# A change to a kernel

A Trainium2 kernel in raw Bass. Each change is traced through the code before it is run; then its result is given, and at the end why.

## The inputs

From the reference program:

~~~python
kernel_name = 'mk_adj_resnorm_d4_adj_r2_82d9f9'
~~~

The reference program's inputs, by name, type and shape:

~~~text
x: float32 [4096, 64]
adj: float32 [4096, 4096]
L0_gnn_weight: float32 [64, 64]
L0_gnn_bias: float32 [64]
L1_gnn_W1: float32 [64, 64]
L1_gnn_wih1: float32 [192, 64]
L1_gnn_whh1: float32 [192, 64]
L1_gnn_bih1: float32 [192]
L1_gnn_bhh1: float32 [192]
L1_gnn_W2: float32 [64, 64]
L1_gnn_wih2: float32 [192, 64]
L1_gnn_whh2: float32 [192, 64]
L1_gnn_bih2: float32 [192]
L1_gnn_bhh2: float32 [192]
L2_gnn_W: float32 [64, 64]
L3_gnn_W: float32 [64, 128]
~~~

## The kernel

This version passes the check below. Parts that the changes do not touch are left out, as marked.

~~~python
from contextlib import ExitStack
import concourse.bass as bass
from concourse import mybir
N, D = 4096, 64
P = 128
JB = N // P
GC = 512
G = N // GC
B = GC // P
Q = G // 2
JP = JB // 2
NLOAD = 16
MAX_NEIGH = 100
STEP = 128
KEEP = 127 * STEP
CUT = KEEP - MAX_NEIGH * STEP
SCALE = 256.0
GATE = 4096.0
EPS = 1e-5
LAYERS = 5
EARLY = JB - 2 * B
MASKED = (6, 2)
STEPS = []
# ... lines 24 to 28 left out
NS = len(STEPS)
NM = len(MASKED)
ALU = mybir.AluOpType
ACT = mybir.ActivationFunctionType
AX = mybir.AxisListType.X
F32, F16, BF16 = mybir.dt.float32, mybir.dt.float16, mybir.dt.bfloat16
FP8, I16 = mybir.dt.float8e4, mybir.dt.int16
def build(nc, a):
    with ExitStack() as ctx:
        def sb(name, shape, dt=F32):
            return ctx.enter_context(nc.sbuf_tensor(name, shape, dt))
        def ps(name, shape):
            return ctx.enter_context(nc.psum_tensor(name, shape, F32))
        def sem(name):
            return ctx.enter_context(nc.semaphore(name))
# ... lines 44 to 46 left out
        m = work[:, 0:2 * GC].rearrange("p (i c) -> p i c", i=2)
        m16 = work[:, 2 * GC:3 * GC].bitcast(F16).rearrange("p (i c) -> p i c", i=2)
        small = [work[:, 3 * GC + i * B * D:3 * GC + (i + 1) * B * D].rearrange("p (b d) -> p b d", b=B) for i in range(7)]
        wq = work[:, 0:4 * GC].bitcast(I16).rearrange("p (k c) -> p k c", k=B)
        seen = [work[:, (4 + i) * GC:(5 + i) * GC].bitcast(I16) for i in range(2)]
# ... lines 52 to 55 left out
        S = [sb(f"S{i}", [P, JB, 2 * D], F16) for i in range(2)]
# ... lines 57 to 91 left out
        Y = [ps(f"Y{c}", [P, GC]) for c in range(4)]
        both = ps("both", [P, 2, B, 4 * D])
        gates = [both[:, c, :, :] for c in range(2)]
        V = [both[:, 1, 2 * c:2 * c + 2, :].rearrange("p b d -> p (b d)") for c in range(2)]
        def rowsum(odd, half):
            return gates[odd][:, 2 * half, :].rearrange("p (b d) -> p b d", d=D)
# ... lines 98 to 108 left out
        consts_in = sem("consts_in")
        const_ready = sem("const_ready")
        bias_added = sem("bias_added")
        v_done = [sem(f"v_done{c}") for c in range(2)]
        w_ready = [sem(f"w_ready{c}") for c in range(2)]
        v_total = [sem(f"v_total{c}") for c in range(2)]
        dsum_ready = sem("dsum_ready")
        dsum_used = sem("dsum_used")
        dsum_step = sem("dsum_step")
        masked_ready = sem("masked_ready")
        masked_used = sem("masked_used")
        seen_step = sem("seen_step")
        deg_picked = [sem(f"deg_picked{c}") for c in range(2)]
        deg_in = sem("deg_in")
        deg_step = sem("deg_step")
        dinv_pow = sem("dinv_pow")
        dinv_ready = sem("dinv_ready")
        y_done = sem("y_done")
        y_half = sem("y_half")
        m_hi = sem("m_hi")
        m_ready = sem("m_ready")
        y0_out = [sem(f"y0_out{c}") for c in range(2)]
        y_out = sem("y_out")
        combined = sem("combined")
        own_done = sem("own_done")
        opened = sem("opened")
        seeded = sem("seeded")
        sums_read = sem("sums_read")
        rz_ready = sem("rz_ready")
        n_in = sem("n_in")
        n_ready = sem("n_ready")
        chain = sem("chain")
        var_ready = sem("var_ready")
        rstd_ready = sem("rstd_ready")
        rows0_ready = sem("rows0_ready")
        rows_ready = sem("rows_ready")
        xT_in = [sem(f"xT_in{g}") for g in range(G)]
        hi_ready = sem("hi_ready")
        t_ready = sem("t_ready")
        s_ready = sem("s_ready")
        stored = sem("stored")
        UNITS = [[(g * B, B) for g in range(G)] for _ in range(LAYERS)]
        UNITS[-1][-1:] = [(JB - B, B // 2), (JB - B // 2, B // 2)]
        def adj_tile(q, jb, c):
            return adjT[:, q, jb, c * GC:(c + 1) * GC]
        def bank(layer, g):
            return Y[(layer * G + g + 2) % 4] if layer else Y[g % 2]
        TURNS = {1: 16, 2: 32, 4: 48}
        CONSTS = 13
        X_PARTS = [(G - 1, G), (G - 3, G - 1), (0, G - 3)]
        X_PART = {g: i for i, (lo, hi) in enumerate(X_PARTS) for g in range(lo, hi)}
        block = ctx.enter_context(nc.Block())
        @block.sync
        def _(sp):
            for i, (lo, hi) in enumerate(X_PARTS):
                if i == 2:
                    sp.wait_ge(first_tile, 16)
                sp.dma_start(xrow[:, lo * B:hi * B, :], a["xrow"][:, lo * B:hi * B, :]).then_inc(x_in[i], 16)
            sp.wait_ge(load[3], 16)
            sp.dma_start(biases[:, :], a["biases"].to_broadcast([P, 13 * D])).then_inc(biases_in, 16)
            sp.dma_start(w_y[:, :], a["w_y"]).then_inc(w_y_in, 16)
            sp.dma_start(gate_pack, a["w_gates"]).then_inc(gate_in, 16)
            for layer in TURNS:
                for g in range(G):
                    sp.wait_ge(s_ready, layer * G + g + 1)
                    if layer > 1:
                        sp.wait_ge(combined, min(layer, 3) * G - G + g + 1)
                    sp.dma_start_transpose(x16[:, g * GC:(g + 1) * GC].rearrange("p (b r) -> p b r", b=B),
                                           S[layer % 2][:, g * B:(g + 1) * B, :].rearrange("p b d -> p (b d)"))\
                        .then_inc(xT_in[g], 16)
            for u, (b0, nb) in enumerate(UNITS[-1]):
                sp.wait_ge(rows_ready, 3 * G + u + 1)
                sp.dma_start(a["out"][:, b0:b0 + nb, :], xrow[:, b0:b0 + nb, :]).then_inc(stored, 16)
            sp.wait_ge(stored, 16 * len(UNITS[-1]))
        @block.gpsimd
        def _(pool):
            def root(n, blocks):
                pool.wait_ge(var_ready, n + 1)
                nc.gpsimd.tensor_tensor(rstd[:, 0:blocks], stat[:, 2, 0:blocks], mhalf[:, 0:blocks], ALU.pow)\
                    .then_inc(rstd_ready, 1)
            def split_rows(layer, g):
                blk = slice(g * B, (g + 1) * B)
                pool.wait_ge(rows_ready, (layer - 1) * G + g + 1)
                scale = dinvS[:, blk] if layer == 2 else scaleb[:, 0:B]
                pool.wait_ge(s_ready, (layer + 1) * G + g)
                rows = hrow if layer == 1 else xrow
                nc.gpsimd.tensor_tensor(ts[:, :, :], rows[:, blk, :], scale[:, :, None].to_broadcast([P, B, D]), ALU.mult)\
                    .then_inc(t_ready, 1)
                pool.wait_ge(t_ready, (layer - 1) * G + g + 1)
                pool.wait_ge(hi_ready, (layer - 1) * G + g + 1)
                s = S[(layer + 1) % 2][:, blk, :]
                nc.gpsimd.tensor_tensor(s[:, :, D:2 * D], ts[:, :, :], s[:, :, 0:D], ALU.subtract).then_inc(s_ready, 1)
            for q in range(Q):
                for n in range(JP):
                    i = q * JP + n
                    if i >= NLOAD:
                        pool.wait_ge(load[i % NLOAD], 16 * (i // NLOAD))
                    jp = JP - 1 - n
                    if i == 0:
                        for half, landed in ((1, first_tile), (0, load[0])):
                            pool.dma_start(adjT[:, q, 2 * jp + half, :], a["adjT"][q, jp][:, 2 * GC * half:2 * GC * (half + 1)])\
                                .then_inc(landed, 16)
                    else:
                        pool.dma_start(adjT[:, q, 2 * jp:2 * jp + 2, :], a["adjT"][q, jp]).then_inc(load[i % NLOAD], 16)
                    if i == 2 * NLOAD - 2:
                        pool.wait_ge(const_ready, CONSTS)
                        pool.wait_ge(biases_in, 16)
                        pool.wait_ge(s_ready, G)
                        nc.gpsimd.tensor_tensor(xrow[:, :, :], xrow[:, :, :],
                                                bias0[:, None, :].to_broadcast([P, JB, D]), ALU.add).then_inc(bias_added, 1)
                    if q >= 2 and n == 5:
                        root(q - 2, 2 * B)
            root(Q - 2, 2 * B)
            root(Q - 1, 2 * B)
            pool.wait_ge(deg_step, 1)
            nc.gpsimd.tensor_tensor(dinv[:, :], deg1[:, :], mhalf[:, :], ALU.pow).then_inc(dinv_pow, 1)
            for g in range(G):
                split_rows(1, g)
            pool.wait_ge(dinv_ready, 2)
            for layer in (2, 3, 4):
                for g, (_, nb) in enumerate(UNITS[layer]):
                    n = Q + (layer - 2) * G + g
                    root(n, nb)
                    if layer == 2 and g < G - 1:
                        pool.wait_ge(rstd_ready, n + 1)
                        nc.gpsimd.tensor_tensor(xrow[:, g * B:(g + 1) * B, :], zc[:, :, :],
                                                rstd[:, 0:B, None].to_broadcast([P, B, D]), ALU.mult).then_inc(rows_ready, 1)
                    if layer < 4:
                        split_rows(layer, g)
        @block.scalar
        def _(act):
            act.dma_start(consts[:, 0:P], a["consts"][:, 0:P]).then_inc(tri_in, 16)
            act.dma_start(consts[:, P:3 * P], a["consts"][:, P:3 * P]).then_inc(consts_in, 16)
            def take_y(layer, g):
                e = layer * G + g
                act.wait_ge(y_done, e + 1)
                if layer == 0:
                    if g >= 2:
                        act.wait_ge(combined, g - 1)
                    nc.scalar.activation(yT[:, 0, :], Y[0][:, :], ACT.Copy).then_inc(y0_out[0], 1)
                    return
                nb = UNITS[layer][g][1]
                if layer in (1, 2):
                    if e < G + 2:
                        act.wait_ge(combined, e - 1)
                    else:
                        act.wait_ge(y_out, e - G - 1)
                    nc.scalar.activation(yT[D:P, e % 2, :], bank(layer, g)[0:D, :], ACT.Copy, scale=1.0 / SCALE).then_inc(y_half, 1)
                else:
                    act.wait_ge(combined, e - 1)
                    nc.scalar.activation(yT[:, e % 2, 0:nb * P], bank(layer, g)[:, 0:nb * P], ACT.Copy).then_inc(y_out, 1)
            def hi_of_m(layer, g):
                e = layer * G + g
                act.wait_ge(y_out, e - G + 1)
                if e >= G + 2:
                    act.wait_ge(combined, e - 1)
                nc.scalar.activation(m16[D:P, e % 2, :], m[D:P, e % 2, :], ACT.Copy).then_inc(m_hi, 1)
            def hi_of_rows(layer, g):
                blk = slice(g * B, (g + 1) * B)
                hi = S[(layer + 1) % 2][:, blk, 0:D]
                if layer == 2:
                    act.wait_ge(t_ready, G + g + 1)
                    nc.scalar.activation(hi, ts[:, :, :], ACT.Copy).then_inc(hi_ready, 1)
                else:
                    act.wait_ge(rows_ready, (layer - 1) * G + g + 1)
                    rows = hrow if layer == 1 else xrow
                    nc.scalar.activation(hi, rows[:, blk, :], ACT.Copy, scale=SCALE).then_inc(hi_ready, 1)
            for q in range(Q):
                tiles = 0
                for s, (kind, at) in enumerate(STEPS):
                    for c in range(2):
                        act.wait_ge(v_done[c], q * NS + s + 1)
                        if kind == "quad":
                            e = q * NM + MASKED.index(at)
                            if e >= 2:
                                act.wait_ge(masked_ready, B * (e - 1))
                            nc.scalar.activation(seen[e % 2][:, c * GC:(c + 1) * GC], V[c][:, :], ACT.Relu, bias=keep[:, 0:1])\
                                .then_inc(w_ready[c], 1)
                        else:
                            nc.scalar.activation(wgt[:, c, tiles % 2, :], V[c][:, :], ACT.Relu).then_inc(w_ready[c], 1)
                    tiles += kind == "tile"
                take_y(0, 2 * q)
            def seed(layer, g):
                e = (layer - 1) * G + g
                if layer == 1 and g < 2:
                    act.wait_ge(opened, g + 1)
                    act.wait_ge(gate_const, 4)
                else:
                    act.wait_ge(n_in, e - 1)
                nc.scalar.activation(gates[g % 2][:, :, :], gbias[:, layer - 1, None, :].to_broadcast([P, B, 4 * D]), ACT.Copy)\
                    .then_inc(seeded, 1)
            def gate(layer, g):
                e = layer * G + g
                act.wait_ge(combined, e + 1)
                if e > G + 1:
                    act.wait_ge(rows_ready, e - G - 1)
                nc.scalar.activation(rz[g % 2], gates[g % 2][:, :, D:3 * D], ACT.Sigmoid, scale=1.0 / GATE)\
                    .then_inc(rz_ready, 1)
            def new(layer, g):
                act.wait_ge(n_in, (layer - 1) * G + g + 1)
                nc.scalar.activation(nn[:, :, :], t2[:, :, :], ACT.Tanh).then_inc(n_ready, 1)
            for layer in range(1, LAYERS):
                units = len(UNITS[layer])
                if layer == 1:
                    seed(1, 0)
                    seed(1, 1)
                take_y(layer, 0)
                if layer in (1, 2):
                    hi_of_m(layer, 0)
                else:
                    take_y(layer, 1)
                for g in range(units):
                    if layer in (1, 2):
                        if g < G - 1:
                            take_y(layer, g + 1)
                        gate(layer, g)
                        if g < G - 1:
                            hi_of_m(layer, g + 1)
                        new(layer, g)
                        if g < G - 2:
                            seed(layer, g + 2)
                        elif layer == 1:
                            seed(2, g + 2 - G)
                        if g >= 2:
                            hi_of_rows(layer, g - 1)
                    if layer >= 3 and 1 <= g < units - 1:
                        take_y(layer, g + 1)
                    if layer in (1, 2) and g == 1:
                        hi_of_rows(layer, 0)
                    if layer == 3:
                        hi_of_rows(layer, g)
                if layer in (1, 2):
                    hi_of_rows(layer, G - 1)
        @block.vector
        def _(dve):
            steps, last = [0], [0, 0]
            def did(ins):
                steps[0] += 1
                ins.then_inc(chain, 1)
            def after():
                dve.wait_ge(chain, steps[0])
            def both_halves(step, signal=None):
                for h in range(2):
                    if last[h] > 0:
                        dve.wait_ge(chain, last[h])
                    ins = step(h)
                    if h == 1 and signal is not None:
                        ins.then_inc(signal, 1)
                    else:
                        did(ins)
                        last[h] = steps[0]
            def halves(blocks):
                return [slice(h * blocks // 2, (h + 1) * blocks // 2) for h in range(2)]
            def norm(n, z, zc, sq, dst, ready):
                H = halves(z.shape[1])
                size = [P, z.shape[1] // 2, D]
                both_halves(lambda h: nc.vector.tensor_reduce(stat[:, 0, H[h]], z[:, H[h], :], AX, ALU.add))
                both_halves(lambda h: nc.vector.scalar_tensor_tensor(
                    out=zc[:, H[h], :], in0=stat[:, 0, H[h], None].to_broadcast(size), scalar=-1.0 / D,
                    in1=z[:, H[h], :], op0=ALU.mult, op1=ALU.add))
                both_halves(lambda h: nc.vector.tensor_tensor(sq[:, H[h], :], zc[:, H[h], :], zc[:, H[h], :], ALU.mult))
                both_halves(lambda h: nc.vector.tensor_reduce(stat[:, 1, H[h]], sq[:, H[h], :], AX, ALU.add))
                both_halves(lambda h: nc.vector.tensor_scalar(stat[:, 2, H[h]], stat[:, 1, H[h]], 1.0 / D, EPS,
                                                              ALU.mult, ALU.add), var_ready)
                if dst is None:
                    return
                dve.wait_ge(rstd_ready, n + 1)
                blocks = z.shape[1]
                nc.vector.tensor_tensor(dst, zc, rstd[:, 0:blocks, None].to_broadcast([P, blocks, D]), ALU.mult)\
                    .then_inc(ready, 1)
            def take_y(layer, g):
                e = layer * G + g
                if layer == 0:
                    dve.wait_ge(y_done, e + 1)
                    if g >= 2:
                        dve.wait_ge(combined, g - 1)
                    nc.vector.tensor_copy(yT[:, 1, :], Y[1][:, :]).then_inc(y0_out[1], 1)
                else:
                    dve.wait_ge(y_half, e - G + 1)
                    nc.vector.scalar_tensor_tensor(out=m[D:P, e % 2, :], in0=bank(layer, g)[D:P, :], scalar=1.0 / SCALE,
                                                   in1=yT[D:P, e % 2, :], op0=ALU.mult, op1=ALU.add).then_inc(y_out, 1)
            def m_lo(e):
                dve.wait_ge(m_hi, e - G + 1)
                nc.vector.tensor_tensor(m16[0:D, e % 2, :], m[D:P, e % 2, :], m16[D:P, e % 2, :], ALU.subtract)\
                    .then_inc(m_ready, 1)
            def rows0_out(q):
                dve.wait_ge(rstd_ready, q + 1)
                nc.vector.tensor_tensor(xrow[:, 2 * q * B:(2 * q + 2) * B, :], wide[1],
                                        rstd[:, :, None].to_broadcast([P, 2 * B, D]), ALU.mult).then_inc(rows0_ready, 1)
            def rows0(q, out=True):
                pair = xrow[:, 2 * q * B:(2 * q + 2) * B, :]
                if q == 0:
                    dve.wait_ge(bias_added, 1)
                dve.wait_ge(combined, 2 * q + 2)
                both_halves(lambda h: nc.vector.tensor_tensor(wide[0][:, h * B:(h + 1) * B, :], rowsum(0, h),
                                                              pair[:, h * B:(h + 1) * B, :], ALU.add))
                norm(q, wide[0], wide[1], wide[2], pair if out else None, rows0_ready)
            def pick_degree(q, c):
                dve.wait_ge(v_total[c], q + 1)
                if q >= 1:
                    dve.wait_ge(deg_in, 2 * q)
                nc.vector.tensor_tensor(picked[c], V[c][:, :].rearrange("p (b c) -> p b c", c=P),
                                        identity[:, None, :].to_broadcast([P, B, P]), ALU.mult)\
                    .then_inc(deg_picked[c], 1)
            def sum_degree(q):
                for c in range(2):
                    e = 2 * q + c
                    dve.wait_ge(deg_picked[c], q + 1)
                    nc.vector.tensor_reduce(degsum[:, e * B:(e + 1) * B], picked[c], AX, ALU.add).then_inc(deg_in, 1)
            def split_rows0(q):
                blk = slice(2 * q * B, (2 * q + 2) * B)
                dve.wait_ge(rows0_ready, q + 1)
                did(nc.vector.tensor_scalar(S[1][:, blk, 0:D], xrow[:, blk, :], SCALE, None, ALU.mult))
                after()
                nc.vector.scalar_tensor_tensor(out=S[1][:, blk, D:2 * D], in0=xrow[:, blk, :], scalar=SCALE,
                                               in1=S[1][:, blk, 0:D], op0=ALU.mult, op1=ALU.subtract).then_inc(s_ready, 2)
            def sum_quad(q, quad):
                e = q * NM + MASKED.index(quad)
                i = q * JP + 2 * (G - 1 - quad)
                a4 = [adjT[:, q, quad * B + k, :] for k in range(B)]
                if e >= 1:
                    dve.wait_ge(dsum_used, e)
                dve.wait_ge(load[i % NLOAD], 16 * (i // NLOAD + 1))
                nc.vector.tensor_tensor(dsum[0], a4[3], a4[2], ALU.add, saturate=False).then_inc(dsum_step, 1)
                i += 1
                dve.wait_ge(load[i % NLOAD], 16 * (i // NLOAD + 1))
                nc.vector.tensor_tensor(dsum[1], a4[1], a4[0], ALU.add, saturate=False).then_inc(dsum_step, 1)
                dve.wait_ge(dsum_step, 2 * e + 2)
                nc.vector.tensor_tensor(dsum[0], dsum[0], dsum[1], ALU.add, saturate=False).then_inc(dsum_ready, 1)
            def mask_quad(q, quad):
                e = q * NM + MASKED.index(quad)
                s = STEPS.index(("quad", quad))
                p0, a4 = seen[e % 2], [adjT[:, q, quad * B + k, :] for k in range(B)]
                def weights(k, seen_now):
                    if e >= 1:
                        dve.wait_ge(masked_used, B * (e - 1) + B - k)
                    nc.vector.scalar_tensor_tensor(out=wq[:, k, :], in0=seen_now, scalar=0.0, in1=a4[k], op0=ALU.max, op1=ALU.mult)\
                        .then_inc(masked_ready, 1)
                def pass_tile(k, seen_now, out):
                    nc.vector.scalar_tensor_tensor(out=out, in0=a4[k], scalar=-float(STEP), in1=seen_now, op0=ALU.mult, op1=ALU.add)\
                        .then_inc(seen_step, 1)
                for c in range(2):
                    dve.wait_ge(w_ready[c], q * NS + s + 1)
                if e >= 1:
                    dve.wait_ge(masked_ready, B * e)
                pass_tile(3, p0, seen2)
                weights(3, p0)
                dve.wait_ge(seen_step, 3 * e + 1)
                dve.wait_ge(masked_ready, B * e + 1)
                pass_tile(2, seen2, p0)
                weights(2, seen2)
                dve.wait_ge(seen_step, 3 * e + 2)
                dve.wait_ge(masked_ready, B * e + 2)
                pass_tile(1, p0, seen2)
                weights(1, p0)
                dve.wait_ge(seen_step, 3 * e + 3)
                weights(0, seen2)
            nc.vector.memset(cutw[:, :], -float(CUT) / P).then_inc(const_ready, 1)
            nc.vector.memset(ones[:, :], 1.0).then_inc(const_ready, 1)
            dve.wait_ge(tri_in, 16)
            nc.vector.tensor_copy(tri[:, :], consts[:, 0:P]).then_inc(const_ready, 1)
            dve.wait_ge(consts_in, 16)
            nc.vector.tensor_copy(fix[:, :], consts[:, P:2 * P]).then_inc(const_ready, 1)
            for g in range(G - 1, -1, -1):
                blk = slice(g * B, (g + 1) * B)
                dve.wait_ge(x_in[X_PART[g]], 16)
                did(nc.vector.tensor_scalar(S[0][:, blk, 0:D], xrow[:, blk, :], SCALE, None, ALU.mult))
                after()
                nc.vector.scalar_tensor_tensor(out=S[0][:, blk, D:2 * D], in0=xrow[:, blk, :], scalar=SCALE,
                                               in1=S[0][:, blk, 0:D], op0=ALU.mult, op1=ALU.subtract).then_inc(s_ready, 1)
                if g == G - 1:
                    nc.vector.memset(mhalf[:, :], -0.5).then_inc(const_ready, 1)
                    nc.vector.memset(scaleb[:, :], SCALE).then_inc(const_ready, 1)
                    nc.vector.tensor_copy(eye8[:, :], consts[:, 2 * P:3 * P], saturate=False).then_inc(const_ready, 1)
                    nc.vector.memset(keep[:, :], float(KEEP)).then_inc(const_ready, 1)
                    nc.vector.scalar_tensor_tensor(out=tri_sum[:, :], in0=identity, scalar=-float(KEEP), in1=consts[:, 0:P],
                                                   op0=ALU.mult, op1=ALU.add).then_inc(const_ready, 1)
                    nc.vector.scalar_tensor_tensor(out=fix_sum[:, :], in0=identity, scalar=float(KEEP), in1=consts[:, P:2 * P],
                                                   op0=ALU.mult, op1=ALU.add).then_inc(const_ready, 1)
            sum_quad(0, MASKED[0])
            mask_quad(0, MASKED[0])
            dve.wait_ge(w_y_in, 16)
            nc.vector.tensor_scalar(w_y[:, 0:2 * D], w_y[:, 0:2 * D], 1.0 / SCALE, None, ALU.mult).then_inc(const_ready, 1)
            did(nc.vector.tensor_scalar(w_a16[:, 0, :], w_y[:, 2 * D:3 * D], SCALE, None, ALU.mult))
            after()
            nc.vector.scalar_tensor_tensor(out=w_a16[:, 1, :], in0=w_y[:, 2 * D:3 * D], scalar=SCALE, in1=w_a16[:, 0, :],
                                           op0=ALU.mult, op1=ALU.subtract).then_inc(const_ready, 1)
            nc.vector.tensor_scalar(w_y[:, 3 * D:4 * D], w_y[:, 3 * D:4 * D], 2.0 ** (127 - MAX_NEIGH) / SCALE, None,
                                    ALU.mult).then_inc(const_ready, 1)
            dve.wait_ge(gate_in, 16)
            did(nc.vector.tensor_scalar(wx16[:, :, 0, :], w_h, GATE / SCALE, None, ALU.mult))
            after()
            nc.vector.scalar_tensor_tensor(out=wx16[:, :, 1, :], in0=w_h, scalar=GATE / SCALE, in1=wx16[:, :, 0, :],
                                           op0=ALU.mult, op1=ALU.subtract).then_inc(gate_const, 1)
            dve.wait_ge(biases_in, 16)
            nc.vector.tensor_tensor(gbias[:, :, D:3 * D], gbias[:, :, D:3 * D], brz, ALU.add).then_inc(gate_const, 1)
            dve.wait_ge(gate_const, 2)
            nc.vector.tensor_scalar(gbias[:, :, :], gbias[:, :, :], GATE, None, ALU.mult).then_inc(gate_const, 1)
            dve.wait_ge(gate_const, 3)
            for q in range(Q):
                if q >= 1:
                    sum_quad(q, MASKED[0])
                    rows0(q - 1, False)
                    mask_quad(q, MASKED[0])
                    rows0_out(q - 1)
                    split_rows0(q - 1)
                for quad in MASKED[1:]:
                    sum_quad(q, quad)
                    mask_quad(q, quad)
                pick_degree(q, 0)
                pick_degree(q, 1)
                take_y(0, 2 * q + 1)
                if q == 0:
                    dve.wait_ge(gate_prod, 2)
                    prod = gates[0][:, 0:4:2, 0:3 * D]
                    did(nc.vector.tensor_scalar(wm16[:, :, 0, :], prod, GATE, None, ALU.mult))
                    after()
                    nc.vector.scalar_tensor_tensor(out=wm16[:, :, 1, :], in0=prod, scalar=GATE, in1=wm16[:, :, 0, :],
                                                   op0=ALU.mult, op1=ALU.subtract).then_inc(gate_const, 1)
                if q < Q - 1:
                    sum_degree(q)
            rows0(Q - 1)
            split_rows0(Q - 1)
            def degrees():
                sum_degree(Q - 1)
                dve.wait_ge(deg_in, G)
                nc.vector.tensor_scalar(deg1[:, :], degsum[:, :], -1.0 / STEP, 1.0 - CUT / STEP, ALU.mult, ALU.add)\
                    .then_inc(deg_step, 1)
                dve.wait_ge(deg_step, 1)
                nc.vector.reciprocal(rdeg[:, :], deg1[:, :]).then_inc(dinv_ready, 1)
            def gated(layer, g, old):
                e = layer * G + g
                if g == 0:
                    take_y(layer, 0)
                    m_lo(e)
                if g < G - 1:
                    take_y(layer, g + 1)
                dve.wait_ge(rz_ready, e - G + 1)
                H = halves(B)
                gate_sums, rz_of = gates[g % 2], rz[g % 2]
                both_halves(lambda h: nc.vector.scalar_tensor_tensor(
                    out=t1[:, H[h], :], in0=gate_sums[:, H[h], 0:D], scalar=1.0 / GATE, in1=rz_of[:, H[h], 0:D],
                    op0=ALU.mult, op1=ALU.mult))
                both_halves(lambda h: nc.vector.scalar_tensor_tensor(
                    out=t2[:, H[h], :], in0=gate_sums[:, H[h], 3 * D:4 * D], scalar=1.0 / GATE, in1=t1[:, H[h], :],
                    op0=ALU.mult, op1=ALU.add), n_in)
                if g < G - 1:
                    m_lo(e + 1)
                dve.wait_ge(n_ready, e - G + 1)
                both_halves(lambda h: nc.vector.tensor_tensor(t1[:, H[h], :], old[:, H[h], :], nn[:, H[h], :], ALU.subtract))
                both_halves(lambda h: nc.vector.tensor_tensor(t2[:, H[h], :], t1[:, H[h], :], rz_of[:, H[h], D:2 * D], ALU.mult))
                both_halves(lambda h: nc.vector.tensor_tensor(z[:, H[h], :], t2[:, H[h], :], nn[:, H[h], :], ALU.add))
            degrees()
            for layer in range(1, LAYERS):
                if layer == 2:
                    dve.wait_ge(dinv_pow, 1)
                    nc.vector.tensor_scalar(dinvS[:, :], dinv[:, :], SCALE, None, ALU.mult).then_inc(dinv_ready, 1)
                    dve.wait_ge(dinv_ready, 2)
                for g, (b0, nb) in enumerate(UNITS[layer]):
                    e = layer * G + g
                    blk, H = slice(b0, b0 + nb), halves(nb)
                    if layer == 1:
                        gated(1, g, xrow[:, blk, :])
                        both_halves(lambda h: nc.vector.tensor_scalar(hrow[:, b0 + 2 * h:b0 + 2 * h + 2, :], z[:, H[h], :], 0.0,
                                                                      None, ALU.max), rows_ready)
                        continue
                    if layer == 2:
                        gated(2, g, hrow[:, blk, :])
                        both_halves(lambda h: nc.vector.scalar_tensor_tensor(
                            out=z[:, H[h], :], in0=z[:, H[h], :], scalar=0.0, in1=xrow[:, blk, :][:, H[h], :],
                            op0=ALU.max, op1=ALU.add))
                    if layer == 3:
                        dve.wait_ge(combined, e + 1)
                        both_halves(lambda h: nc.vector.tensor_tensor(
                            t2[:, H[h], :], rowsum(g % 2, 0)[:, H[h], :],
                            dinv[:, blk][:, H[h], None].to_broadcast([P, nb // 2, D]), ALU.mult), sums_read)
                        dve.wait_ge(sums_read, g + 1)
                        both_halves(lambda h: nc.vector.tensor_tensor(z[:, H[h], :], t2[:, H[h], :], xrow[:, blk, :][:, H[h], :],
                                                                      ALU.add))
                    if layer == 4:
                        dve.wait_ge(own_done, g + 1)
                        both_halves(lambda h: nc.vector.scalar_tensor_tensor(
                            out=t1[:, H[h], :], in0=rowsum(g % 2, 1)[:, H[h], :], scalar=SCALE ** -2,
                            in1=xrow[:, blk, :][:, H[h], :], op0=ALU.mult, op1=ALU.add))
                        dve.wait_ge(combined, e + 1)
                        both_halves(lambda h: nc.vector.tensor_tensor(
                            t2[:, H[h], :], rowsum(g % 2, 0)[:, H[h], :],
                            rdeg[:, blk][:, H[h], None].to_broadcast([P, nb // 2, D]), ALU.mult), sums_read)
                        dve.wait_ge(sums_read, G + g + 1)
                        both_halves(lambda h: nc.vector.tensor_tensor(z[:, H[h], :], t1[:, H[h], :], t2[:, H[h], :], ALU.add))
                    if layer == 2 and g >= 1:
                        dve.wait_ge(rows_ready, G + g)
                    norm(Q + (layer - 2) * G + g, z[:, 0:nb, :], zc[:, 0:nb, :], sq[:, 0:nb, :],
                         None if layer == 2 and g < G - 1 else xrow[:, blk, :], rows_ready)
        @block.tensor
        def _(pe):
            def combine(layer, g):
                e = layer * G + g
                if layer in (1, 2):
                    pe.wait_ge(seeded, e - G + 1)
                elif layer == 3 and g < 2:
                    pe.wait_ge(n_in, 2 * G - 1 + g)
                elif layer >= 3:
                    pe.wait_ge(sums_read, e - 3 * G - 1)
                b0, nb = UNITS[layer][g]
                if layer in TURNS:
                    pe.wait_ge(xT_in[min(g, G - 1)], TURNS[layer])
                if layer == 4:
                    for b in range(nb):
                        for part in range(2):
                            c0 = (b0 + b) * P
                            mm = nc.tensor.matmul(rowsum(g % 2, 1)[:, b, :], x16[:, c0:c0 + P], w_a16[:, part, :],
                                                  start=(part == 0), stop=(part == 1))
                    mm.then_inc(own_done, 1)
                if layer == 0:
                    pe.wait_ge(y0_out[g % 2], g // 2 + 1)
                    if g >= 2:
                        pe.wait_ge(rows0_ready, g // 2)
                elif layer in (1, 2):
                    pe.wait_ge(m_ready, e - G + 1)
                else:
                    pe.wait_ge(y_out, e - G + 1)
                for b in range(nb):
                    c0 = (b0 + b) * P
                    y = yT[:, g % 2, b * P:(b + 1) * P]
                    if layer == 0:
                        mm = nc.tensor.matmul(rowsum(0, g % 2)[:, b, :], y, w_y[:, 3 * D:4 * D], start=True, stop=True)
                    if layer in (1, 2):
                        l, to = layer - 1, gates[g % 2][:, b, :]
                        for part in range(2):
                            nc.tensor.matmul(to[:, 0:3 * D], x16[:, c0:c0 + P], wx16[:, l, part, :], start=False,
                                             stop=True, skip_group_check=True)
                        for part in range(2):
                            mm = nc.tensor.matmul(to[:, D:4 * D], m16[:, g % 2, b * P:(b + 1) * P], wm16[:, l, part, :],
                                                  start=False, stop=True, skip_group_check=True)
                    if layer == 3:
# ... lines 645 to 648 left out
            TILES = [jb for kind, jb in STEPS if kind == "tile"]
            def weigh(q, jb, c):
                if jb == JB - 1 and q >= 1:
                    pe.wait_ge(y0_out[c], q)
                if q == 0 and jb % B == B - 1:
                    pe.wait_ge(s_ready, G - jb // B)
                mm = nc.tensor.matmul(Y[c][:, :], S[0][:, jb, :], wgt[:, c, TILES.index(jb) % 2, :].bitcast(BF16),
                                      start=(jb == JB - 1), stop=(jb == 0), skip_group_check=True)
                if jb == 0:
                    mm.then_inc(y_done, 1)
            def weigh_masked(q, quad, k, c):
                e = q * NM + MASKED.index(quad)
                if c == 0:
                    pe.wait_ge(masked_ready, B * e + B - k)
                    if q == 0 and k == B - 1:
                        pe.wait_ge(s_ready, G - quad)
                mm = nc.tensor.matmul(Y[c][:, :], S[0][:, quad * B + k, :], wq[:, k, c * GC:(c + 1) * GC].bitcast(BF16),
                                      start=False, stop=False, skip_group_check=True)
                if c == 1:
                    mm.then_inc(masked_used, 1)
            def count(q, c, s, which, stop=False):
# ... lines 670 to 678 left out
                mm = nc.tensor.matmul(V[c][:, :], (tri_sum, fix_sum)[which][:, :], dsum[0][:, c * GC:(c + 1) * GC],
                                      start=False, stop=stop, skip_group_check=True)
                if which == 1 and c == 1:
                    mm.then_inc(dsum_used, 1)
                return mm
# ... lines 684 to 687 left out
            FILL = {17: (0, 1), 18: (2, 3, 4), 19: (5, 6), 20: (7,), 21: (8,), 22: (9, 10), 23: (11, 12), 24: (13, 14), 25: (15,)}
            MASKED_AT = {10: ((6, 3, 0),), 11: ((6, 3, 1),), 12: ((6, 2, 0),), 13: ((6, 2, 1),), 14: ((6, 1, 0), (6, 1, 1)), 15: ((6, 0, 0),), 16: ((6, 0, 1),), 20: ((2, 3, 0),), 21: ((2, 3, 1),), 22: ((2, 2, 0), (2, 2, 1)), 23: ((2, 1, 0),), 24: ((2, 1, 1),), 25: ((2, 0, 0), (2, 0, 1))}
            def slot(q, s):
                if q >= 1 and s == 3:
                    if q == 1:
                        pe.wait_ge(const_ready, CONSTS)
                        pe.wait_ge(gate_const, 4)
                    combine(0, 2 * q - 2)
                    combine(0, 2 * q - 1)
                for quad, k, c in MASKED_AT.get(s, ()):
                    weigh_masked(q, quad, k, c)
                for u in FILL.get(s, ()) if q >= 1 else ():
                    jb = (q - 1) * 2 * B + u // 2
                    product(1, u % 2, jb, jb + 1)
            def layer0():
                for q in range(Q):
                    for s, (kind, at) in enumerate(STEPS):
                        if q == 0 and s == 0:
                            pe.wait_ge(first_tile, 16)
                        elif q == 0 and s == 1:
                            pe.wait_ge(load[0], 16)
                        elif kind == "tile" and at % 2 == 1:
                            i = q * JP + (JB - 1 - at) // 2
                            pe.wait_ge(load[i % NLOAD], 16 * (i // NLOAD + 1))
                        for c in range(2):
# ... lines 713 to 717 left out
                            else:
                                if q == 0 and s == 1:
                                    pe.wait_ge(const_ready, 4)
                                pe.wait_ge(w_ready[c], q * NS + s)
                                count(q, c, s - 1, 1)
                            count(q, c, s, 0).then_inc(v_done[c], 1)
                            if s >= 1 and STEPS[s - 1][0] == "tile":
                                weigh(q, STEPS[s - 1][1], c)
                        slot(q, s)
# ... lines 727 to 735 left out
            def product(layer, g, first, last):
                if first == last:
                    return
                if first == 0:
                    if layer == 1 and 2 <= g < 4:
                        pe.wait_ge(y0_out[g - 2], Q)
                    elif layer > 1 or g >= 4:
                        pe.wait_ge(y_out, (layer - 1) * G + g - 3)
                b0, nb = UNITS[layer][g]
                q, c0 = b0 // (2 * B), b0 % (2 * B) * P
                cols = adjT[:, q, :, c0:c0 + nb * P]
                for jb in range(first, last):
                    if g < 4 and jb % B == 0:
                        pe.wait_ge(s_ready, layer * G + jb // B + 1)
                    mm = nc.tensor.matmul(bank(layer, g)[:, 0:nb * P], S[layer % 2][:, jb, :], cols[:, jb, :],
                                          start=(jb == 0), stop=(jb == JB - 1), skip_group_check=True)
# ... lines 752 to 757 left out
            def open_gates():
                pe.wait_ge(rows0_ready, Q)
                for half in range(2):
                    mm = nc.tensor.matmul(gates[0][:, 2 * half:2 * half + 2, :].rearrange("p b d -> p (b d)"), cutw[:, :],
                                          ones[:, :], start=True, stop=True)
                mm.then_inc(opened, 1)
                pe.wait_ge(deg_picked[0], Q)
                pe.wait_ge(deg_picked[1], Q)
                for c in range(2):
                    mm = nc.tensor.matmul(V[c][:, :], cutw[:, :], ones[:, :], start=True, stop=True)
                mm.then_inc(opened, 1)
# ... lines 769 to 872 left out
def kernel(x, adj, L0_gnn_weight, L0_gnn_bias, L1_gnn_W1, L1_gnn_wih1, L1_gnn_whh1, L1_gnn_bih1, L1_gnn_bhh1,
# ... lines 874 to 877 left out
    def flat(v):
        return np.ascontiguousarray(v)
    def placed(v, axis, back=False):
        shape = v.shape
        v = v.reshape(*shape[:axis], G, GC, *shape[axis + 1:])
        quads = [np.take(v, quad, axis) for quad in range(G)]
        for quad in MASKED:
            u = quads[quad]
            u = u.reshape(*u.shape[:axis], *((B, P) if back else (P, B)), *u.shape[axis + 1:])
            quads[quad] = np.swapaxes(u, axis, axis + 1).reshape(quads[quad].shape)
        return np.stack(quads, axis).reshape(shape)
# ... lines 889 to 914 left out
    aps = {n: nc.dram_tensor(f"in_{n}", v.shape, mybir.dt.from_np(v.dtype), kind="ExternalInput").ap()
           for n, v in arrays.items()}
    aps["out"] = nc.dram_tensor("out_rows", (P, JB, D), F32, kind="ExternalOutput").ap()
# ... lines 918 to 923 left out
~~~

## The check

Each version is built for the chip and then run in the instruction-level simulator with its race detector on. The run must end, and the outputs must be finite and agree with the reference within bounds. A version can fail by a data race, a semaphore race, a deadlock, NaN or inf, wrong values, a read of memory that it has not written, or a refusal by the build. The simulator fills memory that was never written with NaN and refuses most reads of bytes that still belong to an earlier tile. The race detector takes semaphore waits and drains, with what follows from them, as order. Queue order serves between TensorE's matmuls and transposes, except in the row-tile case below; on another engine it does not order a compute instruction's write after an earlier compute instruction's read, whatever the distance. It also counts as data races, when nothing orders them, two engines on one PSUM bank and 32-partition quadrant, reads included; two matmuls from different row tiles of one tiling mode into one bank and quadrant; and two Pool instructions in which different Q7 cores both read or both write the same 16 partitions, the cores being counted from each operand's start partition. A wait on an engine's compute instruction covers its earlier compute instructions. Most reads of SBUF or PSUM bytes last written under another tensor's name are refused, padding included.

## Change 1, to the kernel above

~~~diff
--- before.py
+++ after.py
@@ -222,12 +222,22 @@
             root(Q - 1, 2 * B)
             pool.wait_ge(deg_step, 1)
             nc.gpsimd.tensor_tensor(dinv[:, :], deg1[:, :], mhalf[:, :], ALU.pow).then_inc(dinv_pow, 1)
+            def m_lo(e):
+                pool.wait_ge(m_hi, e - G + 1)
+                nc.gpsimd.tensor_tensor(m16[0:D, e % 2, :], m[D:P, e % 2, :], m16[D:P, e % 2, :], ALU.subtract)\
+                    .then_inc(m_ready, 1)
+            m_lo(G)
             for g in range(G):
+                if g < G - 1:
+                    m_lo(G + g + 1)
                 split_rows(1, g)
             pool.wait_ge(dinv_ready, 2)
+            m_lo(2 * G)
             for layer in (2, 3, 4):
                 for g, (_, nb) in enumerate(UNITS[layer]):
                     n = Q + (layer - 2) * G + g
+                    if layer == 2 and g < G - 1:
+                        m_lo(2 * G + g + 1)
                     root(n, nb)
                     if layer == 2 and g < G - 1:
                         pool.wait_ge(rstd_ready, n + 1)
@@ -387,10 +397,6 @@
                     dve.wait_ge(y_half, e - G + 1)
                     nc.vector.scalar_tensor_tensor(out=m[D:P, e % 2, :], in0=bank(layer, g)[D:P, :], scalar=1.0 / SCALE,
                                                    in1=yT[D:P, e % 2, :], op0=ALU.mult, op1=ALU.add).then_inc(y_out, 1)
-            def m_lo(e):
-                dve.wait_ge(m_hi, e - G + 1)
-                nc.vector.tensor_tensor(m16[0:D, e % 2, :], m[D:P, e % 2, :], m16[D:P, e % 2, :], ALU.subtract)\
-                    .then_inc(m_ready, 1)
             def rows0_out(q):
                 dve.wait_ge(rstd_ready, q + 1)
                 nc.vector.tensor_tensor(xrow[:, 2 * q * B:(2 * q + 2) * B, :], wide[1],
@@ -540,8 +546,9 @@
                 e = layer * G + g
                 if g == 0:
                     take_y(layer, 0)
-                    m_lo(e)
                 if g < G - 1:
+                    if e >= G + 1:
+                        dve.wait_ge(m_ready, e - G)
                     take_y(layer, g + 1)
                 dve.wait_ge(rz_ready, e - G + 1)
                 H = halves(B)
@@ -552,8 +559,6 @@
                 both_halves(lambda h: nc.vector.scalar_tensor_tensor(
                     out=t2[:, H[h], :], in0=gate_sums[:, H[h], 3 * D:4 * D], scalar=1.0 / GATE, in1=t1[:, H[h], :],
                     op0=ALU.mult, op1=ALU.add), n_in)
-                if g < G - 1:
-                    m_lo(e + 1)
                 dve.wait_ge(n_ready, e - G + 1)
                 both_halves(lambda h: nc.vector.tensor_tensor(t1[:, H[h], :], old[:, H[h], :], nn[:, H[h], :], ALU.subtract))
                 both_halves(lambda h: nc.vector.tensor_tensor(t2[:, H[h], :], t1[:, H[h], :], rz_of[:, H[h], D:2 * D], ALU.mult))
~~~

### Trace

1. The hunks.
- Hunk 1 (Pool): adds `m_lo(e)` on GpSimd. It waits `m_hi >= e - G + 1`, reads `m[D:P, e % 2]` and `m16[D:P, e % 2]`, writes `m16[0:D, e % 2]` and increments `m_ready`. Calls: `m_lo(G)` first, `m_lo(G + g + 1)` before `split_rows(1, g)`, `m_lo(2 * G)` after `dinv_ready >= 2`, and `m_lo(2 * G + g + 1)` before `root(n, nb)` in layer 2.
- Hunk 2 (DVE): removes the DVE `m_lo` with its wait on `m_hi`.
- Hunk 3 (DVE): removes `m_lo(e)` at g = 0 and adds `dve.wait_ge(m_ready, e - G)` for e >= G + 1 before `take_y(layer, g + 1)`.
- Hunk 4 (DVE): removes `m_lo(e + 1)`.
Constants: G = 8, B = 4, D = 64, Q = 4; e runs 8..15 in layer 1 and 16..23 in layer 2.

2. Counts. Pool issues `m_lo` for e = 8, 9..15, 16, 17..23, so after `m_lo(e)` `m_ready` = e − 7. PE waits `m_ready >= e - G + 1` = e − 7, the same value. ACT's `hi_of_m` gives `m_hi` = e − 7, which matches the Pool wait. Each semaphore has one incrementing engine, and 16 increments are made.

3. Operands. All three are in SBUF (`work`). Both inputs start at partition 64 and the output starts at partition 0. The bytes and tensor names are those DVE used before. `m[D:P]` is written by DVE `take_y` and `m16[D:P]` by ACT `hi_of_m`. The latter waits `y_out >= e - 7`, so the `m_hi` wait orders both writers before the read. The Trainium skill does not say whether a Pool `tensor_tensor` may mix fp32 and fp16 inputs or write to another start partition, so a refusal stays a possibility.

4. Deadlock in layer 1? `m_lo(9)` needs `m_hi >= 2`, from `hi_of_m(1, 1)`, issued after `gate(1, 0)`. That needs `combined >= 9`, hence `m_ready >= 1`, from `m_lo(8)`, which is issued earlier on Pool. `m_lo(10)` stands after `split_rows(1, 0)`, which waits `hi_ready >= 1`. ACT issues `hi_of_rows(1, 0)` at the end of trip g = 1, after `gate(1, 1)` (needs `m_lo(9)`, done), `hi_of_m(1, 2)` and `new(1, 1)`. None of these needs `m_ready >= 3`. Middle trip: `split_rows(1, 3)` needs `hi_of_rows(1, 3)` in ACT trip 4, whose `gate(1, 4)` needs `m_lo(12)`, issued in Pool trip 3 before the split. Last: `split_rows(1, 6)` needs ACT trip 7 and `m_lo(15)`, issued in Pool trip 6. The chain advances. PE's order of `product` and `combine` in layer1 and layer2 is left out.

5. Deadlock in layer 2? `m_lo(17)` precedes `root(4)` and needs `hi_of_m(2, 1)`, which follows `gate(2, 0)` and `y_out >= 10`. DVE gives that after its new wait `m_ready >= 8`. `m_lo(18)` follows `split_rows(2, 0)`, which waits `hi_ready >= 9`, from `hi_of_rows(2, 0)` at the end of ACT trip 1. That trip's `new(2, 1)` needs DVE `gated(2, 1)`, which waits `m_ready >= 9` (`m_lo(16)`) and `rz_ready >= 10` (`m_lo(17)`), both already issued. DVE's `norm` at g = 0 has `dst` None and does not wait on Pool. No cycle appears in the printed lines.

6. DVE overwriting `m` while Pool reads it? `take_y(layer, g + 1)` writes slot (e + 1) % 2, last read by `m_lo(e − 1)`, which makes `m_ready` = e − 8. The new wait is exactly that: e = 9 waits for 1, e = 14 for 6, e = 16 for 8. At e = 16, `take_y(2, 0)` writes slot 0 without the new wait; its reader is `m_lo(14)`. DVE waited `rz_ready >= 7` in `gated(1, 6)`, which follows `gate(1, 6)`, `combined >= 15` and PE's `m_ready >= 7`. That chain orders it, taking `combined` as counting `combine` completions.

7. `m16`. `hi_of_m(e)` waits `combined >= e - 1`, so `combine(e − 2)` and with it `m_lo(e − 2)` are complete before `m16[D:P]` is rewritten. Pool's write of `m16[0:D]` follows through `m_hi`, after PE's read of that slot.

8. First touch of aliased bytes. `m` and `m16` overlap `wq` (`work[:, 0:4 * GC]`). `m_lo(8)` follows `y_out >= 1`, a DVE instruction issued after all `weights`, and PE's last `weigh_masked` precedes the product behind `y_done`. Both orders reach Pool through `m_hi`.

9. Pool neighbours and Q7 cores. The Trainium skill, GPSIMD Engine Reference, warns that consecutive Pool instructions are no barrier between cores. The check counts a race when different cores both read or both write the same 16 partitions, with cores counted from each operand's start partition. `m_lo` reads from partition 64, so cores 0..3 read partitions 64..127. A 128-partition Pool instruction reads partitions 64..127 with cores 4..7. The writes agree: partitions 0..63 are written by cores 0..3 in both kinds. So the question is whether a full-width Pool instruction is unordered against an `m_lo`.

10. Before `m_lo(8)`. The preceding instruction is the `pow` reading `deg1[:, :]` and `mhalf[:, :]` on 128 partitions, incrementing `dinv_pow`. `m_lo(8)` waits only `m_hi >= 1`. Does that follow `dinv_pow`? The only printed wait on it is DVE's at `layer == 2`, far later. `m_hi >= 1` follows `y_out >= 1`, DVE's `take_y(1, 0)`, which follows `dve.wait_ge(rstd_ready, q + 1)` for the last `root` but not the `pow`. The `pow` and `m_lo(8)` are unordered, and partitions 64..79 are read by core 4 in one and core 0 in the other.

11. After `m_lo(9)`. The multiply in `split_rows(1, 0)` reads `hrow` on 128 partitions and waits `rows_ready >= 1` and `s_ready >= 16`. `rows_ready >= 1` follows `rz_ready >= 1`, hence `m_lo(8)` only; DVE first waits on `m_lo(9)` through `rz_ready >= 2` in `gated(1, 1)`. So `m_lo(9)` and that multiply are unordered. Likewise `m_lo(10)` follows the subtract of `split_rows(1, 0)` with only `m_hi >= 3`, and no printed wait on `s_ready >= 17` precedes that increment. In layer 2, `root(4)` waits `var_ready`, which does not cover `m_lo(17)`.

12. Weighing. Counts match, the data hazards on `m` and `m16` are closed by waits, and no deadlock shows. The pairs of steps 10 and 11 read different bytes, but the rule is stated per 16 partitions and includes read against read, and no wait orders them on any schedule. The first met would be the `pow` against `m_lo(8)`. A build refusal of the shifted Pool operands would come earlier but is only possible. The forecast is a data race between Q7 cores.

Verdict before the run: it fails with a data race (chance of passing: 24 in 100).

### Result

The version failed with a data race.

~~~text
RaceCondition: Serialization hazard (Pool instruction with Q7 core 4 reading SBUF partitions 64-79 then Pool instruction with Q7 core 0 reading SBUF partitions 64-79): the earlier instruction is Pool instruction #76 and engine Pool is only synchronized with Pool instructions through #75 when the current instruction issues; two Q7 cores both reading, or both writing, the same 16 SBUF partitions at the same time can corrupt data and hang the Pool engine (seen on trn2 hardware). Make the Pool engine wait for the earlier instruction's completion before it issues the current one.
Earlier instruction:
I-271 :  PL TensorTensor wait:S[deg_step]>=1 out=[dt.float32@dinv_set:[[32, 128], [1, 32]]] in=[dt.float32@deg1_set:[[32, 128], [1, 32]], dt.float32@mhalf_set:[[32, 128], [1, 32]]] op=AluOpType.pow  update:S[dinv_pow]++1
Current instruction:
I-273 :  PL TensorTensor wait:S[m_hi]>=1 out=[dt.float16@work_set+2048:[[8192, 64], [1, 512]]] in=[dt.float32@work_set+262144:[[4096, 64], [1, 512]], dt.float16@work_set+526336:[[8192, 64], [1, 512]]] op=AluOpType.subtract  update:S[m_ready]++1
~~~

## Trying a fix

Step 10 found it: Pool #76 (I-271) is the `pow`, reading 64-79 with core 4; I-273 is `m_lo(8)`, reading them with core 0 after only `m_hi >= 1`. Step 11's boundaries need waits too, including `m_lo(16)` after `split_rows(1, 7)`.

~~~diff
--- before.py
+++ after.py
@@ -199,4 +199,5 @@
                 s = S[(layer + 1) % 2][:, blk, :]
                 nc.gpsimd.tensor_tensor(s[:, :, D:2 * D], ts[:, :, :], s[:, :, 0:D], ALU.subtract).then_inc(s_ready, 1)
+                pool.wait_ge(s_ready, (layer + 1) * G + g + 1)
             for q in range(Q):
                 for n in range(JP):
@@ -227,4 +228,6 @@
                 nc.gpsimd.tensor_tensor(m16[0:D, e % 2, :], m[D:P, e % 2, :], m16[D:P, e % 2, :], ALU.subtract)\
                     .then_inc(m_ready, 1)
+                pool.wait_ge(m_ready, e - G + 1)
+            pool.wait_ge(dinv_pow, 1)
             m_lo(G)
             for g in range(G):
~~~

Every full-width Pool instruction before an `m_lo` is now complete through `dinv_pow` or `s_ready`, and each `m_lo` completes before the next one. The added counts, `e - G + 1` and `(layer + 1) * G + g + 1`, are reached by the instruction just issued, so they add no cycle between engines. The remaining risk is an ordering that DVE's old `m_lo` supplied, or the left-out TensorE order; the printed chains appear to cover both. Chance of passing: 87 in 100.

The patched version passed the check.

The pass confirms that the patched waits order the Q7 hazards in the simulator; it was not run on a chip, and no wait was tested alone. The patch cures the fault and keeps `m_lo` on Pool. It adds more waits than needed: `m_lo(9)` waits for `m_lo(8)` and `m_lo(17)` for `m_lo(16)`, though their cores match. The `s_ready` waits after `split_rows(2, 6)`, `split_rows(2, 7)` and all of layer 3 precede no `m_lo`. The fix text is wrong that `m_lo(16)` needs a new wait after `split_rows(1, 7)`. Its `m_hi >= 9` follows `y_out >= 9`, `y_half >= 9` and `y_done >= 17`, and `product(2, 0)` waits `s_ready >= 24` at `jb` = 28, which is that split's subtract; this takes the left-out increment of `y_done` as the end of the product.

## Why change 1 failed

The message states the deciding rule: two Q7 cores must not both read, or both write, the same 16 SBUF partitions unordered. The check counts the cores from each operand's start partition. Before the change, the printed Pool compute instructions all started at partition 0, so the cores of neighbours matched without a wait. The message says the overlap can corrupt data and hang Pool on trn2.

The trace in hindsight. Step 10 decided it. One quotation in it is false: `dve.wait_ge(rstd_ready, q + 1)` stands in `rows0_out`, which runs only for q = 0 to 2, while the wait for the last `root` is `dve.wait_ge(rstd_ready, n + 1)` in `norm`, reached from `rows0(Q - 1)`; the step's conclusion stands. Step 7 states its wait too widely: `hi_of_m` waits on `combined` only for `e >= G + 2`, so not at e = 8 and 9, where no earlier `combine` has read that slot of `m16`. The result settles step 3's doubt, since the build accepted the shifted, mixed-dtype Pool operands. The patched version keeps those operands and the added DVE wait, and its pass agrees with steps 4 to 8 in the simulator. The failing run stopped before step 11's pairs; they are likely races of the same kind, and the patched version orders each of them. Steps 4 and 5 rested on PE's left-out order, steps 6 and 7 on the unprinted increment of `combined`, and step 8 on the unprinted increment of `y_done` in `product`.

To carry over. When an instruction is moved onto GpSimd and its operands start at other partitions than those of its Pool neighbours, work out which Q7 core reads and writes each 16 partitions in it and in the Pool instructions before and after it. Where different cores both read, or both write, the same 16 partitions, check that the earlier instruction's completion is ordered before the later one, by a wait or an explicit drain on Pool or by a chain of waits through other engines, even when both only read and touch different tensors.
